# A change to a kernel

A Trainium2 kernel in raw Bass. Each change is traced through the code before it is run; then its result is given, and at the end why.

## The inputs

From the reference program:

~~~python
kernel_name = 'mk_decoder_preln_d1_seqx_r4_af5c03'
~~~

The reference program's inputs, by name, type and shape:

~~~text
x: float32 [8, 256, 512]
ctx_2048: float32 [8, 256, 512]
L0_attn_Wq: float32 [512, 512]
L0_attn_Wkv: float32 [512, 512]
L0_attn_Wo: float32 [512, 512]
L0_attn_bo: float32 [512]
L0_xattn_ssm_kernel: float32 [32, 512]
L0_xattn_D: float32 [32]
L0_ffn_gate_w: float32 [64, 512]
L0_ffn_e_bias: float32 [64]
L0_ffn_w1: float32 [64, 256, 512]
L0_ffn_w2: float32 [64, 512, 256]
L0_ffn_shared_up_w: float32 [1024, 512]
L0_ffn_shared_down_w: float32 [512, 1024]
~~~

## The kernel

This version passes the check below. Parts that the changes do not touch are left out, as marked.

~~~python
import numpy as np
from contextlib import ExitStack
import concourse.bass as bass
from concourse import mybir
P = 128
B, S, D = 8, 256, 512
T = B * S
NT = T // P
DC = D // P
H, KVH, HD = 16, 8, 32
NEG = -1e9
WIN, GLOB = 128, 64
QB = 3
SH, SD = 32, 8
NPAIR = 36
E, K, NG, TKG, CAP, I = 64, 6, 8, 4, 128, 256
SHD = 1024
ROWS = T + P
XW = D + E
EPS = 1e-5
NBANK = 8
class Fills:
    def __init__(self, before, names, times=1):
        self.before, self.at, per = list(before), {}, [0] * NBANK
        for name, bank in names:
            assert name not in self.at, name
            self.at[name] = (bank, per[bank])
            per[bank] += 1
        self.per = per
        self.after = [a + times * b for a, b in zip(before, per)]
    def bank(self, name):
        return self.at[name][0]
    def free(self, name, i=0):
        bank, n = self.at[name]
        return (self.before[bank] + n + 1) + i * self.per[bank]
    def drained(self, name, i=0):
        return self.free(name, i) + 1
    def all_drained(self, bank):
        return self.after[bank] + 1
    def filled(self, name, i=0):
        bank, n = self.at[name]
        return (self.before[bank] + n + 1) + i * self.per[bank]
def program(nc, a, out):
    f32, u32 = mybir.dt.float32, mybir.dt.uint32
    ALU, ACT, AX = mybir.AluOpType, mybir.ActivationFunctionType, mybir.AxisListType
    V, G, A, TE = nc.vector, nc.gpsimd, nc.scalar, nc.tensor
    ds = bass.ds
    toep = nc.dram_tensor("toeplitz_rows", (SH, P + D), f32, kind="Internal").ap()
    xrows = nc.dram_tensor("token_rows", (ROWS, XW), f32, kind="Internal").ap()
    acc = [nc.dram_tensor(f"routed_sum{k}", (ROWS, D), f32, kind="Internal").ap() for k in range(2)]
    ctx = ExitStack()
    with ctx:
        def sb(name, shape, dt=f32):
            return ctx.enter_context(nc.sbuf_tensor(name, shape, dt))
        def sem(name):
            return ctx.enter_context(nc.semaphore(name))
        X = sb("residual", [P, NT, D])
        QT2 = sb("features_T", [P, DC, T])
        x3T = QT2
        ident = sb("ident", [P, P])
        stats1 = sb("stats1", [P, 4, 6])
# ... lines 62 to 68 left out
        zeros = sb("zeros", [P, D])
        kpad = sb("padded_kernels", [SH, P + D])
        dcol = sb("skip_gain", [SH, 1])
        idxU = sb("slot_rows_u32", [P, E + 8], u32)
        idxg = sb("gather_rows", [P, 8], u32)
        idxs = sb("scatter_rows", [P, 2], u32)
        AREA = 34400
        arena = sb("arena", [P, AREA])
        place = [0]
        def carve(shape, at=None, rows=P):
            n = int(np.prod(shape))
            if at is not None:
                place[0] = at
            v = arena[0:rows, place[0]:place[0] + n]
            place[0] += n
            assert place[0] <= AREA, place[0]
            if len(shape) > 1:
                names = "abcde"[:len(shape)]
                v = v.rearrange(f"p ({' '.join(names)}) -> p {' '.join(names)}",
                                **{c: s for c, s in zip(names, shape)})
            return v
# ... lines 90 to 106 left out
        prob = carve([2, KVH, QB, P])
        pT_at = place[0]
        pT = carve([KVH, QB, P])
        negmax = carve([2, KVH, QB])
        rowsum = carve([2, KVH, QB])
        rinv = carve([2, KVH, QB])
        osb = carve([QB, D // 2])
        oT = carve([4, S])
        inv_s = carve([64])
        asum = carve([4])
        edec = carve([4])
        cgate = carve([3])
        tq = carve([3, D], at=pT_at)
        tk = carve([3, D // 2])
        NTR = 4
        O2 = carve([DC, B, S], at=0)
        tring = carve([NTR, D])
        cring = carve([NTR, DC * B, 12])
        kvb = carve([2, DC * B, NPAIR])
        qx = carve([2, DC * B, 12])
        prodb = carve([DC * B, 8, 8])
        assert place[0] <= 18944
        NW = 4
        wring = carve([NW, 2048], at=16896)
        suT = carve([DC, SHD])
        sdT = carve([SHD // P, D])
        gwT = carve([DC, E])
        ebias = carve([E])
        tri = carve([64])
        x3 = carve([2, D], at=8192)
        W = carve([NT, E])
        t1 = carve([NT, E])
        t2 = carve([NT, E])
        t3 = carve([NT, E])
        t4 = carve([NT, E])
        t5 = carve([NT, E])
        g1 = carve([NT, 8])
        g2 = carve([NT, 8])
        m8 = carve([NT, 8])
        cnt = carve([NT])
        assert place[0] <= 16896, place[0]
        rev = carve([T], at=12288, rows=E)
        key = carve([T], rows=E)
# ... lines 150 to 154 left out
        UE = 8
# ... lines 156 to 160 left out
        FG = 2
        fin = carve([2, 2, FG, D], at=0)
        ps = ctx.enter_context(nc.psum_tensor("ps", [P, NBANK, 512], f32))
        full = [sem(f"bank{k}_filled") for k in range(NBANK)]
        empt = [sem(f"bank{k}_drained") for k in range(NBANK)]
# ... lines 166 to 174 left out
        xln_ready = sem("xln_ready")
        bo_added = sem("bo_added")
        asum_ready = sem("asum_ready")
        edec_ready = sem("edec_ready")
        cgate_ready = sem("cgate_ready")
        tq_ready = sem("rope_cos_part_ready")
        rope_ready = sem("rope_ready")
        max_ready = sem("row_max_ready")
        prob_ready = sem("prob_ready")
        stats2_ready = sem("ln2_stats_ready")
        rstd2_ready = sem("ln2_rstd_ready")
        xl2_ready = sem("xl2_ready")
        head_loaded = [sem(f"head_slot{k}_loaded") for k in range(NTR)]
        kv_ready = sem("kv_products_ready")
        qx_ready = sem("q_cyclic_ready")
        ffnw_loaded = sem("ffn_weights_loaded")
        conv_filled = [sem(f"head_slot{k}_multiplied") for k in range(NTR)]
        conv_used = [sem(f"head_slot{k}_products_taken") for k in range(NTR)]
        conv_done = sem("heads_convolved")
        stats3_ready = sem("ln3_stats_ready")
        rstd3_ready = sem("ln3_rstd_ready")
        x3_ready = [sem(f"x3_slot{k}_ready") for k in range(2)]
        x3_written = [sem(f"x3_slot{k}_written") for k in range(2)]
        score_ready = sem("exp_logits_ready")
        sel_ready = sem("selection_ready")
        rev_ready = sem("token_keys_ready")
        gates_ready = sem("gates_ready")
        gates_written = sem("gates_written")
        idxf_ready = sem("slot_tokens_ready")
        idx_ready = sem("slot_rows_ready")
        hid_ready = sem("shared_hidden_ready")
        wexp_loaded = [sem(f"expert_weights_slot{k}_loaded") for k in range(NW)]
        xg_loaded = [sem(f"gathered_slot{k}_loaded") for k in range(UE)]
        hsq_ready = sem("expert_hidden_ready")
        y_filled = [sem(f"expert_out_slot{k}_filled") for k in range(UE)]
        y_ready = [sem(f"expert_rows{k}_ready") for k in range(2)]
        y_added = [sem(f"expert_rows{k}_added") for k in range(2)]
# ... lines 212 to 218 left out
        def rot(*fills):
            for f in fills:
                names.append((f, 4 + turn[0] % 4))
                turn[0] += 1
        def scores(b, c):
            names.extend(((("s", b, c, g), g) for g in range(4)))
# ... lines 225 to 232 left out
        scores(1, 1)
        rot(*[("pv", 0, q) for q in range(QB)])
        rot(*[("pT", 1, 0, q) for q in range(QB)])
        rot(("mean", 0), *[("oT", 0, c) for c in range(2)])
        rot(*[("pT", 1, 1, q) for q in range(QB)])
        rot(*[("wo", 0, h) for h in range(2)])
        rot(*[("pv", 1, q) for q in range(QB)])
        rot(("mean", 1), *[("oT", 1, c) for c in range(2)])
        rot(*[("wo", 1, h) for h in range(2)])
        ORDER_A = [x for x, _ in names]
        FA = Fills([0] * NBANK, names, 4)
        FQ = Fills(FA.after, [(("x2T", t), 4 + t % 4) for t in range(NT)])
        names = [(("o", t), t % 4) for t in range(NT)] + [(("x3T", t), t % 2) for t in range(NT)]
        names += [(("logit", 0), 2), (("logit", 1), 3)]
        names += [(("selT", q), 4 + q) for q in range(4)] + [(("idxT",), 7)]
        FC = Fills(FQ.after, names)
        names = []
        for c in range(4):
            names += [(("up", c, j), j % 4) for j in range(SHD // P)]
            names += [(("dn", c, j), 4 + j % 2) for j in range(4)]
        FS = Fills(FC.after, names)
        FE = Fills(FS.after, [(("xgT", s), s % 2) for s in range(UE)] + [(("h", s), 2 + s % 2) for s in range(UE)],
                   E // UE)
        block = ctx.enter_context(nc.Block())
        @block.sync
        def _(sp):
            for s in (*empt, *conv_used, *conv_filled, *y_filled, *y_ready, hsq_ready):
                sp.sem_inc(s, 1)
            sp.sem_inc(scatter_landed, 2)
            sp.sem_inc(x_loaded, 16)
            with sp.Fori(0, 4) as i:
                sp.wait_ge(x_loaded, i * 16 + 16)
                sp.dma_start(X[:, ds(i * 4, 4), :],
                             a["x"][ds(i * (4 * P), 4 * P), :].rearrange("(t p) d -> p t d", p=P)).then_inc(x_loaded, 16)
            sp.wait_ge(w_loaded, 16 * 6)
            sp.wait_ge(consts_ready, 1)
            for t in range(ROWS // P):
                for k in range(2):
                    sp.dma_start(acc[k][t * P:(t + 1) * P, :], zeros[:]).then_inc(zero_written, 16)
            sp.dma_start(xrows[T:ROWS, 0:D], zeros[:]).then_inc(zero_written, 16)
            sp.dma_start(xrows[T:ROWS, D:XW], zeros[:, 0:E]).then_inc(zero_written, 16)
            sp.wait_ge(xl2_ready, NT)
            for k in range(4, 8):
                sp.wait_ge(empt[k], FQ.all_drained(k))
            sp.wait_ge(toep_written, 16)
            toep_v = bass.AP(toep.tensor, 1, [[P + D, SH], [1, P], [1, D]])
            with sp.Fori(0, SH // NTR) as i:
                for s in range(NTR):
                    sp.wait_ge(conv_filled[s], i + 1)
                    sp.wait_ge(toep_written, 16)
                    sp.dma_start(tring[:, s:s + 1, :], toep_v[ds(i * NTR + s, 1), :, :].rearrange("h p d -> p h d"))\
                      .then_inc(head_loaded[s], 16)
                    sp.dma_start(cring[:, s, :, :].rearrange("p m i -> p (m i)"),
                                 a["ctxE"][ds((i * NTR + s) * P, P), :]).then_inc(head_loaded[s], 16)
            for t in range(NT):
                sp.wait_ge(x3_ready[t % 2], t // 2 + 1)
                sp.dma_start(xrows[t * P:(t + 1) * P, 0:D], x3[:, t % 2, :]).then_inc(x3_written[t % 2], 16)
            sp.wait_ge(gates_ready, 1)
            sp.dma_start(xrows[0:T, D:XW].rearrange("(t p) c -> p t c", p=P), W).then_inc(gates_written, 16)
            with sp.Fori(0, E // UE) as i:
                for s in range(UE):
                    sp.wait_ge(y_filled[(s - NW) % UE], i + (s // NW + 1))
                    sp.wait_ge(gates_ready, 1)
                    sp.dma_start(wring[:, s % NW, :], a["wexp"][ds((i * UE + s) * P, P), :])\
                      .then_inc(wexp_loaded[s % NW], 16)
            for k in range(2):
# ... lines 299 to 315 left out
        def _(pool):
# ... lines 317 to 323 left out
            G.affine_select(out=ident[:], in_=ident[:], compare_op=ALU.not_equal, fill=1.0, base=0,
                            pattern=[[-1, P]], channel_multiplier=1).then_inc(consts_ready, 1)
            pool.wait_ge(small_loaded, 32)
            G.tensor_tensor(kpad[:, P:P + 1], kpad[:, P:P + 1], dcol[:], ALU.add).then_inc(pad_ready, 1)
            pool.wait_ge(w_loaded, 16 * 6)
            with pool.Fori(0, 4) as i:
                pool.wait_ge(stats_ready, i + 1)
                G.tensor_tensor(rstd1[:], meanvar1[:, :, 1], eps[:, 0:4], ALU.add)
                G.drain()
                G.tensor_tensor(rstd1[:], rstd1[:], minus_half[:, 0:4], ALU.pow).then_inc(rstd_ready, 1)
                pool.wait_ge(xln_ready, i * 4 + 4)
                G.tensor_tensor(X[:, ds(i * 4, 4), :], X[:, ds(i * 4, 4), :],
                                bo.unsqueeze(1).broadcast_to((P, 4, D)), ALU.add).then_inc(bo_added, 1)
                for m in range(3):
                    cos = rope[:, min(m, 1), 0, :]
                    kfill = ("kmix",) if m == 0 else ("kv", m - 1)
                    pool.wait_ge(empt[FA.bank(kfill)], FA.drained(kfill, i))
                    pool.wait_ge(empt[FA.bank(("q", m))], FA.drained(("q", m), i))
                    G.tensor_tensor(tk[:, m, :].rearrange("p (h d) -> p h d", d=HD),
                                    ks[:, m, :].rearrange("p (h d) -> p h d", d=HD),
                                    cos.unsqueeze(1).broadcast_to((P, KVH, HD)), ALU.mult)
                    G.tensor_tensor(tq[:, m, :].rearrange("p (h d) -> p h d", d=HD),
                                    qs[:, m, :].rearrange("p (h d) -> p h d", d=HD),
                                    cos.unsqueeze(1).broadcast_to((P, H, HD)), ALU.mult).then_inc(tq_ready, 1)
            pool.wait_ge(stats2_ready, 1)
            G.tensor_tensor(rstd[:], meanvar[:, :, 1], eps[:], ALU.add)
            G.drain()
            G.tensor_tensor(rstd[:], rstd[:], minus_half[:], ALU.pow).then_inc(rstd2_ready, 1)
            qv = QT2[:].rearrange("p l (b s) -> p (l b) s", b=B)
            for k in range(4, 8):
                pool.wait_ge(empt[k], FQ.all_drained(k))
            with pool.Fori(0, SH // NTR) as i:
                for s in range(NTR):
                    h = i * NTR + s
                    pool.wait_ge(conv_used[(s + 2) % NTR], i + (s // 2 + 1))
                    G.tensor_copy(qx[:, s % 2, :, 0:SD], qv[:, :, ds(h * SD, SD)])
                    G.tensor_copy(qx[:, s % 2, :, SD:12], qv[:, :, ds(h * SD, 4)]).then_inc(qx_ready, 1)
                    pool.wait_ge(head_loaded[s], i * 32 + 32)
                    c = cring[:, s, :, :]
                    G.tensor_tensor(kvb[:, s % 2, :, 0:32].rearrange("p m (d i) -> p m d i", d=4),
                                    c[:, :, 0:SD].unsqueeze(2).broadcast_to((P, DC * B, 4, SD)),
                                    bass.AP(c.tensor, c.offset, [list(c.ap[0]), [12, DC * B], [1, 4], [1, SD]]),
                                    ALU.mult)
                    G.tensor_tensor(kvb[:, s % 2, :, 32:36], c[:, :, 0:4], c[:, :, 4:8], ALU.mult)\
                     .then_inc(kv_ready, 1)
            pool.wait_ge(stats3_ready, 1)
            G.tensor_tensor(rstd[:], meanvar[:, :, 1], eps[:], ALU.add)
            G.drain()
            G.tensor_tensor(rstd[:], rstd[:], minus_half[:], ALU.pow).then_inc(rstd3_ready, 1)
            pool.wait_ge(sel_ready, 1)
            G.iota(rev, [[-1, T]], base=T, channel_multiplier=0, allow_small_or_imprecise_dtypes=True)
            G.iota(slotno, [[1, P]], base=0, channel_multiplier=0, allow_small_or_imprecise_dtypes=True)\
             .then_inc(rev_ready, 1)
            for c in range(4):
                for j in range(SHD // P):
                    pool.wait_ge(empt[FS.bank(("up", c, j))], FS.drained(("up", c, j)))
                    G.tensor_tensor(hid[:, c % 2, j, :], hid[:, c % 2, j, :], hid[:, c % 2, j, :], ALU.mult)\
                     .then_inc(hid_ready, 1)
            for k in range(2):
                pool.wait_ge(x3_written[k], 16 * (NT // 2))
            pool.wait_ge(gates_written, 16)
            pool.wait_ge(zero_written, 16 * (2 * (ROWS // P) + 2))
            pool.wait_ge(idx_ready, 1)
            def gather(s):
                pool.indirect_dma_start(xg[:, s, :], None, xrows, bass.IndirectOffsetOnAxis(ap=idxg[:, s:s + 1], axis=0))\
                    .then_inc(xg_loaded[s], 16)
            def scatter(s, i):
                pool.wait_ge(y_ready[s % 2], i * (UE // 2) + (s // 2 + 2))
                pool.sem_inc(scatters_begun, 1)
                pool.indirect_dma_start(acc[s % 2], bass.IndirectOffsetOnAxis(ap=idxs[:, s % 2:s % 2 + 1], axis=0),
                                        ysb[:, s % 2, :], None, compute_op=ALU.add).then_inc(y_added[s % 2], 16)
            def landed(s, i):
                pool.wait_ge(y_added[s % 2], i * (8 * UE) + (16 * (s // 2) + 16))
                pool.sem_inc(scatter_landed, 1)
            last = E // UE - 1
            for s in range(UE):
                gather(s)
            scatter(0, 0)
            with pool.Fori(0, last) as i:
                for s in range(UE):
                    scatter((s + 1) % UE, i + (s + 1) // UE)
# ... lines 405 to 411 left out
        def _(act):
            def load(dst, name, s):
                act.dma_start(dst, a[name]).then_inc(s, 16)
            load(wq, "wq", w_loaded)
            load(kpad[:, P:], "kern", small_loaded)
# ... lines 417 to 421 left out
            load(wo, "wo", w_loaded)
            act.wait_ge(pad_ready, 1)
            act.dma_start(toep[:], kpad[:]).then_inc(toep_written, 16)
            def evacuate(fills, name, i, dst, src, scale=None):
                bank = fills.bank(name)
                act.wait_ge(full[bank], fills.filled(name, i))
                kw = {} if scale is None else {"scale": scale}
                A.activation(dst, src, ACT.Copy, **kw).then_inc(empt[bank], 1)
            def quad(bank, rows=P):
                return ps[0:rows, bank, :].rearrange("p (c t) -> p c t", c=4)
            def exps(b, c, i):
                act.wait_ge(max_ready, i * 4 + 2 * b + c + 1)
                for g in range(4):
                    for q in range(QB):
                        k = 4 * c + g
                        ins = A.activation(prob[:, b, k, q, :], prob[:, b, k, q, :], ACT.Exp,
                                           bias=negmax[:, b, k, q:q + 1], scale=1.0,
                                           accum_out=rowsum[:, b, k, q:q + 1])
                ins.then_inc(prob_ready, 1)
            def probs_T(b, c, q, i):
                name = ("pT", b, c, q)
                evacuate(FA, name, i, pT[:, 4 * c:4 * c + 4, q, :], quad(FA.bank(name)))
            def attended_T(b, i):
                for c in range(2):
                    name = ("oT", b, c)
                    evacuate(FA, name, i,
                             oT[:, 2 * c:2 * c + 2, 64:S].rearrange("p r (q t) -> p q r t", q=QB),
                             ps[:, FA.bank(name), 0:3 * P].rearrange("p (q r t) -> p q r t", q=QB, r=2))
            with act.Fori(0, 4) as i:
                for u in range(4):
                    name = ("xT", u)
                    src = quad(FA.bank(name))
                    if u == 2:
                        act.wait_ge(full[FA.bank(name)], FA.filled(name, i))
                        A.activation(xlnT[:, :, 1, 64:P], src[:, :, 0:64], ACT.Copy)
                        A.activation(xlnT[:, :, 1, 0:64], src[:, :, 64:P], ACT.Copy).then_inc(empt[FA.bank(name)], 1)
                    else:
                        evacuate(FA, name, i, xlnT[:, :, {0: 0, 1: 2, 3: 3}[u], :], src)
                act.wait_ge(asum_ready, i + 1)
                A.activation(edec, asum, ACT.Exp, scale=-1.0).then_inc(edec_ready, 1)
                act.wait_ge(cgate_ready, i + 1)
                for m in range(3):
                    evacuate(FA, ("q", m), i, qs[:, m, :], ps[:, FA.bank(("q", m)), :], scale=cgate[:, m:m + 1])
# ... lines 465 to 468 left out
                bank = FA.bank(("kT", 0))
                act.wait_ge(full[bank], FA.filled(("kT", 0), i))
                for b in range(2):
                    A.activation(kT[:, b, :, 0:64],
                                 ps[:, bank, 0:2 * P].rearrange("p (c t) -> p c t", c=2)[:, :, b * 64:b * 64 + 64],
                                 ACT.Copy)
                A.activation(kT[:, 0, :, 64:192], ps[:, bank, 2 * P:4 * P].rearrange("p (c t) -> p c t", c=2),
                             ACT.Copy).then_inc(empt[bank], 1)
                evacuate(FA, ("kT", 1), i, kT[:, 1, :, 64:192],
                         ps[:, FA.bank(("kT", 1)), 0:2 * P].rearrange("p (c t) -> p c t", c=2))
# ... lines 479 to 482 left out
                exps(1, 0, i)
                probs_T(0, 1, 0, i)
                probs_T(0, 1, 2, i)
                exps(1, 1, i)
                probs_T(1, 0, 0, i)
                probs_T(1, 0, 2, i)
                attended_T(0, i)
                probs_T(1, 1, 0, i)
                probs_T(1, 1, 2, i)
                attended_T(1, i)
            for t in range(NT):
                name = ("x2T", t)
                evacuate(FQ, name, 0, QT2[:, :, t * P:(t + 1) * P], quad(FQ.bank(name)))
            load(suT, "suT", ffnw_loaded)
            load(sdT, "sdT", ffnw_loaded)
            load(gwT, "gwT", ffnw_loaded)
            load(ebias, "ebias", ffnw_loaded)
            load(tri, "tri", ffnw_loaded)
            for t in range(NT):
                name = ("x3T", t)
                evacuate(FC, name, 0, x3T[:, :, t * P:(t + 1) * P], quad(FC.bank(name)))
            for k in range(2):
                act.wait_ge(full[2 + k], FC.filled(("logit", k)))
                A.activation(t1[:, 8 * k:8 * k + 8, :], ps[:, 2 + k, :].rearrange("p (t e) -> p t e", e=E),
                             ACT.Exp, scale=-1.0).then_inc(empt[2 + k], 1)
            for c in range(4):
                for j in range(SHD // P):
                    bank = FS.bank(("up", c, j))
                    if c >= 2 and j == 0:
                        act.wait_ge(full[FS.bank(("dn", c - 2, 3))], FS.filled(("dn", c - 2, 3)))
                    act.wait_ge(full[bank], FS.filled(("up", c, j)))
                    A.activation(hid[:, c % 2, j, :], ps[:, bank, :], ACT.Relu).then_inc(empt[bank], 1)
            with act.Fori(0, E // UE) as i:
                for s in range(UE):
                    evacuate(FE, ("xgT", s), i, xgT[:, s % 2, :, :], quad(FE.bank(("xgT", s))))
                    bank = FE.bank(("h", s))
                    act.wait_ge(full[bank], FE.filled(("h", s), i))
                    act.wait_ge(hsq_ready, i * UE + max(s, 1))
                    A.activation(hrel[:, s % 2, :, :].rearrange("p c t -> p (c t)"), ps[:, bank, 0:2 * P], ACT.Relu)\
                     .then_inc(empt[bank], 1)
        @block.vector
        def _(dve):
            def heads(v):
                return v.rearrange("p (h d) -> p h d", d=HD)
            def scores_out(b, c, i):
                for g in range(4):
                    bank = FA.bank(("s", b, c, g))
                    dve.wait_ge(full[bank], FA.filled(("s", b, c, g), i))
                    V.scalar_tensor_tensor(prob[:, b, 4 * c + g, :, :].rearrange("p q k -> p (q k)"),
                                           ps[:, bank, 0:QB * P], 1.0 / np.sqrt(HD).astype(np.float32).item(),
                                           bias[:, 4 * c + g, :, :].rearrange("p q k -> p (q k)"),
                                           op0=ALU.mult, op1=ALU.add).then_inc(empt[bank], 1)
                V.drain()
                V.tensor_reduce(negmax[:, b, 4 * c:4 * c + 4, :], prob[:, b, 4 * c:4 * c + 4, :, :],
                                axis=AX.X, op=ALU.max, negate=True).then_inc(max_ready, 1)
            def probs_T(b, c, i):
                name = ("pT", b, c, 1)
                bank = FA.bank(name)
                dve.wait_ge(full[bank], FA.filled(name, i))
                V.tensor_copy(pT[:, 4 * c:4 * c + 4, 1, :], ps[:, bank, :].rearrange("p (g t) -> p g t", g=4))\
                 .then_inc(empt[bank], 1)
            def inverse_sums(b, i):
                dve.wait_ge(prob_ready, i * 4 + 2 * b + 2)
                V.reciprocal(rinv[:, b, :, :], rowsum[:, b, :, :])
                V.drain()
            def attended(b, i):
                for q in range(QB):
                    bank = FA.bank(("pv", b, q))
                    dve.wait_ge(full[bank], FA.filled(("pv", b, q), i))
                    V.tensor_tensor(heads(osb[:, q, :]), heads(ps[:, bank, 0:D // 2]),
                                    rinv[:, b, :, q:q + 1].broadcast_to((P, KVH, HD)), ALU.mult)\
                     .then_inc(empt[bank], 1)
            def mean_rows(b, i):
                bank = FA.bank(("mean", b))
                dve.wait_ge(full[bank], FA.filled(("mean", b), i))
                V.tensor_copy(oT[:, :, 0:64].rearrange("p (c r) t -> p c r t", c=2),
                              ps[:, bank, 0:P].rearrange("p (c t) -> p c t", c=2).unsqueeze(2)
                              .broadcast_to((P, 2, 2, 64))).then_inc(empt[bank], 1)
            def project(b, i):
                for h in range(2):
                    bank = FA.bank(("wo", b, h))
                    if b == 0 and h == 0:
                        dve.wait_ge(bo_added, i + 1)
                    dve.wait_ge(full[bank], FA.filled(("wo", b, h), i))
                    xt = X[:, ds(i * 4 + (2 * b + h), 1), :].rearrange("p t d -> p (t d)")
                    V.tensor_tensor(xt, xt, ps[:, bank, :], ALU.add).then_inc(empt[bank], 1)
                V.drain()
                for h in range(2):
                    V.bn_stats(stats[:, ds(i * 4 + (2 * b + h), 1), :].rearrange("p t d -> p (t d)"),
                               X[:, ds(i * 4 + (2 * b + h), 1), :].rearrange("p t d -> p (t d)"))
            dve.wait_ge(w_loaded, 16 * 6)
            with dve.Fori(0, 4) as i:
                dve.wait_ge(x_loaded, i * 16 + 32)
                for u in range(4):
                    V.bn_stats(stats1[:, u, :], X[:, ds(i * 4 + u, 1), :].rearrange("p t d -> p (t d)"))
                V.drain()
                for u in range(4):
# ... lines 580 to 582 left out
                for u in range(4):
                    V.tensor_scalar(xln[:, u, :], X[:, ds(i * 4 + u, 1), :].rearrange("p t d -> p (t d)"),
                                    meanvar1[:, u, 0:1], rstd1[:, u:u + 1], ALU.subtract, ALU.mult)\
                     .then_inc(xln_ready, 1)
                V.drain()
                V.tensor_reduce(asum, xln, axis=AX.X, op=ALU.add, apply_absolute_value=True).then_inc(asum_ready, 1)
                dve.wait_ge(edec_ready, i + 1)
                V.tensor_scalar(edec, edec, 1.0, None, ALU.add)
# ... lines 591 to 610 left out
                for m in range(3):
# ... lines 612 to 615 left out
                    for src, dst, n in ((ks, kr, KVH), (qs, qr, H)):
                        for lo, hi in ((0, 16), (16, 0)):
                            V.tensor_tensor(heads(dst[:, m, :])[:, :, lo:lo + 16], heads(src[:, m, :])[:, :, hi:hi + 16],
                                            sin[:, lo:lo + 16].unsqueeze(1).broadcast_to((P, n, 16)), ALU.mult)
                    V.drain()
                    dve.wait_ge(tq_ready, i * 3 + m + 1)
# ... lines 622 to 631 left out
                probs_T(1, 0, i)
                mean_rows(0, i)
                probs_T(1, 1, i)
                project(0, i)
                inverse_sums(1, i)
                attended(1, i)
                mean_rows(1, i)
                project(1, i)
            V.drain()
            for t in range(NT):
                ins = V.bn_aggr(meanvar[:, t, :], stats[:, t, :])
            ins.then_inc(stats2_ready, 1)
            dve.wait_ge(rstd2_ready, 1)
            for t in range(NT):
                if t >= 4:
                    dve.wait_ge(full[FQ.bank(("x2T", t - 4))], FQ.filled(("x2T", t - 4)))
                V.tensor_scalar(xl2[:, t % 4, :], X[:, t, :], meanvar[:, t, 0:1], rstd[:, t:t + 1],
                                ALU.subtract, ALU.mult).then_inc(xl2_ready, 1)
            pr = prodb.rearrange("p (l b) j k -> p l b j k", l=DC)
            with dve.Fori(0, SH // NTR) as i:
                for s in range(NTR):
                    k0 = 4 * (s % 2)
                    dve.wait_ge(conv_filled[s], i + 2)
                    dve.wait_ge(qx_ready, i * NTR + s + 1)
                    y = ps[:, k0:k0 + DC, 0:B * NPAIR].rearrange("p l (b n) -> p l b n", n=NPAIR)
                    q = qx[:, s % 2, :, :].rearrange("p (l b) j -> p l b j", l=DC)
                    for d in range(4):
                        V.tensor_tensor(pr[:, :, :, :, d], y[:, :, :, 8 * d:8 * d + 8], q[:, :, :, d:d + 8], ALU.mult)
                        if d:
                            V.tensor_tensor(pr[:, :, :, d:8, 3 + d], y[:, :, :, 8 * d:8 * d + 8 - d],
                                            q[:, :, :, 0:8 - d], ALU.mult)
                            V.tensor_tensor(pr[:, :, :, 0:d, 3 + d], y[:, :, :, 8 * d + 8 - d:8 * d + 8],
                                            q[:, :, :, 8 - d:8], ALU.mult)
                    V.tensor_tensor(pr[:, :, :, 0:4, 7], y[:, :, :, 32:36], q[:, :, :, 4:8], ALU.mult)
                    V.tensor_tensor(pr[:, :, :, 4:8, 7], y[:, :, :, 32:36], q[:, :, :, 0:4], ALU.mult)\
                     .then_inc(conv_used[s], 1)
                    V.drain()
                    V.tensor_reduce(O2.rearrange("p l b s -> p (l b) s")[:, :, ds((i * NTR + s) * SD, SD)],
                                    prodb, axis=AX.X, op=ALU.add).then_inc(conv_done, 1)
                    V.drain()
            for t in range(NT):
                bank = FC.bank(("o", t))
                dve.wait_ge(full[bank], FC.filled(("o", t)))
                V.tensor_tensor(X[:, t, :], X[:, t, :], ps[:, bank, :], ALU.add).then_inc(empt[bank], 1)
                V.drain()
                V.bn_stats(stats[:, t, :], X[:, t, :])
            V.drain()
            for t in range(NT):
                ins = V.bn_aggr(meanvar[:, t, :], stats[:, t, :])
            ins.then_inc(stats3_ready, 1)
            dve.wait_ge(rstd3_ready, 1)
            for t in range(NT):
                if t >= 2:
                    dve.wait_ge(full[FC.bank(("x3T", t - 2))], FC.filled(("x3T", t - 2)))
                    dve.wait_ge(x3_written[t % 2], 16 * (t // 2))
                V.tensor_scalar(x3[:, t % 2, :], X[:, t, :], meanvar[:, t, 0:1], rstd[:, t:t + 1],
                                ALU.subtract, ALU.mult).then_inc(x3_ready[t % 2], 1)
            dve.wait_ge(ffnw_loaded, 16 * 5)
            for k in range(2):
# ... lines 691 to 734 left out
            V.drain()
            V.tensor_tensor(t4, t4, tri.unsqueeze(1).broadcast_to(tile64), ALU.mult)
            V.drain()
            V.tensor_tensor(t3, t3, t4, ALU.add)
            V.drain()
            V.tensor_reduce(g2, gt3, axis=AX.X, op=ALU.add)
            V.drain()
            V.tensor_scalar(g2, g2, TKG - 0.5, None, ALU.is_lt)
            V.drain()
            V.tensor_scalar(g1, g2, 1e30, -1e30, ALU.mult, ALU.add)
            V.tensor_tensor(t3.rearrange("p t (g e) -> p (t g) e", e=8), v,
                            g2.rearrange("p t g -> p (t g)").unsqueeze(2).broadcast_to((P, NP8, 8)), ALU.mult)
            V.drain()
            V.tensor_tensor(t3.rearrange("p t (g e) -> p (t g) e", e=8), t3.rearrange("p t (g e) -> p (t g) e", e=8),
# ... lines 749 to 756 left out
            V.drain()
            V.tensor_reduce(cnt, t4, axis=AX.X, op=ALU.add)
            V.tensor_tensor_scan(t2.rearrange("p t e -> p (t e)"), W.rearrange("p t e -> p (t e)"), flat5, 0.0,
                                 ALU.mult, ALU.add)
            V.drain()
            V.tensor_scalar(cnt, cnt, -1.0, K + 0.5, ALU.mult, ALU.add)
            V.drain()
            V.tensor_tensor(t2, t2, cnt.unsqueeze(2).broadcast_to(tile64), ALU.is_lt)
            V.drain()
            V.tensor_tensor(t2, t2, t5, ALU.mult)
            V.drain()
            V.tensor_tensor(t2, t2, t4, ALU.add).then_inc(sel_ready, 1)
            V.drain()
            V.tensor_tensor(W, t2, t1, ALU.mult)
            V.drain()
            V.tensor_reduce(cnt, W, axis=AX.X, op=ALU.add)
            V.drain()
            V.tensor_scalar(cnt, cnt, 1e-20, None, ALU.add)
            V.drain()
            V.reciprocal(cnt, cnt)
            V.drain()
            V.tensor_tensor(W, W, cnt.unsqueeze(2).broadcast_to(tile64), ALU.mult)
            V.drain()
            V.tensor_scalar(W, W, 2.5, None, ALU.mult).then_inc(gates_ready, 1)
            V.drain()
            dve.wait_ge(rev_ready, 1)
            for q in range(4):
                bank = FC.bank(("selT", q))
                dve.wait_ge(full[bank], FC.filled(("selT", q)))
                V.tensor_tensor(key[:, q * 512:(q + 1) * 512], ps[0:E, bank, :], rev[:, q * 512:(q + 1) * 512],
                                ALU.mult).then_inc(empt[bank], 1)
            V.drain()
            def best_keys(lo, hi):
                for r in range(lo, hi):
                    V.max(kvals[:, 8 * r:8 * r + 8], key)
                    V.drain()
                    if r < CAP // 8 - 1:
                        V.match_replace(key, kvals[:, 8 * r:8 * r + 8], key, 0.0)
                        V.drain()
            def shared_out(c):
                for j in range(4):
                    bank = FS.bank(("dn", c, j))
                    dve.wait_ge(full[bank], FS.filled(("dn", c, j)))
                    V.tensor_tensor(X[:, 4 * c + j, :], X[:, 4 * c + j, :], ps[:, bank, :], ALU.add)\
                     .then_inc(empt[bank], 1)
# ... lines 802 to 840 left out
        def _(pe):
            def fill(fills, name, i=0):
                bank = fills.bank(name)
                pe.wait_ge(empt[bank], fills.free(name, i))
                return bank
            def product(out_ap, pairs):
                for n, (lhsT, rhs) in enumerate(pairs):
                    ins = TE.matmul(out_ap, lhsT, rhs, start=(n == 0), stop=(n == len(pairs) - 1))
                return ins
            def probs_T(b, c, i):
                pe.wait_ge(prob_ready, i * 4 + 2 * b + c + 1)
                for q in range(QB):
                    bank = fill(FA, ("pT", b, c, q), i)
                    for g in range(4):
                        ins = TE.transpose(ps[:, bank, g * P:(g + 1) * P], prob[:, b, 4 * c + g, q, :], ident[:])
                    ins.then_inc(full[bank], 1)
            def scores(b, c, i):
                for g in range(4):
                    bank = fill(FA, ("s", b, c, g), i)
                    rows = slice(32 * g, 32 * g + 32)
                    for q in range(QB):
                        m, half = (0, b) if q == 0 else (1 + b, q - 1)
                        keys = (kT[rows, b, c, 64:192],
                                kT[rows, b, c, :].rearrange("p (n t) -> p n t", t=64)[:, 0:3:2, :],
                                kT[rows, b, c, 0:P])[q]
                        ins = TE.matmul(ps[:, bank, q * P:(q + 1) * P],
                                        qT[rows, m, half, 2 * c:2 * c + 2, :], keys, start=True, stop=True)
                    ins.then_inc(full[bank], 1)
            def attend(b, i):
                for c in range(2):
                    for q in range(QB):
                        name = ("pT", b, c, q)
                        pe.wait_ge(empt[FA.bank(name)], FA.drained(name, i))
                for q in range(QB):
                    bank = fill(FA, ("pv", b, q), i)
                    for k in range(KVH):
                        ins = TE.matmul(ps[:, bank, k * HD:(k + 1) * HD], pT[:, k, q, :],
                                        vkey[:, b, q, k * HD:(k + 1) * HD], start=True, stop=True)
                    ins.then_inc(full[bank], 1)
            def mean_rows(b, i):
                bank = fill(FA, ("mean", b), i)
                for c in range(2):
                    ins = product(ps[:, bank, c * 64:(c + 1) * 64],
                                  [(vlo[:, b, c * P:(c + 1) * P], inv_s), (vkey[:, b, 0, c * P:(c + 1) * P], inv_s)])
                ins.then_inc(full[bank], 1)
            def attended_T(b, i):
                for q in range(QB):
                    name = ("pv", b, q)
                    pe.wait_ge(empt[FA.bank(name)], FA.drained(name, i))
                for c in range(2):
                    bank = fill(FA, ("oT", b, c), i)
                    for q in range(QB):
                        ins = TE.transpose(ps[:, bank, q * P:(q + 1) * P], osb[:, q, c * P:(c + 1) * P], ident[:])
                    ins.then_inc(full[bank], 1)
            def project(b, i):
                for name in (("mean", b), ("oT", b, 0), ("oT", b, 1)):
                    pe.wait_ge(empt[FA.bank(name)], FA.drained(name, i))
                for h in range(2):
                    bank = fill(FA, ("wo", b, h), i)
                    product(ps[:, bank, :], [(oT[:, k, h * P:(h + 1) * P], wo[:, k, :]) for k in range(4)])\
                        .then_inc(full[bank], 1)
            pe.wait_ge(consts_ready, 1)
            pe.wait_ge(w_loaded, 16 * 6)
            with pe.Fori(0, 4) as i:
                for u in range(4):
                    pe.wait_ge(xln_ready, i * 4 + u + 1)
# ... lines 907 to 960 left out
            for t in range(NT):
                pe.wait_ge(xl2_ready, t + 1)
                bank = fill(FQ, ("x2T", t))
                for c in range(DC):
                    ins = TE.transpose(ps[:, bank, c * P:(c + 1) * P], xl2[:, t % 4, c * P:(c + 1) * P], ident[:])
                ins.then_inc(full[bank], 1)
            for k in range(NBANK):
                pe.wait_ge(empt[k], FQ.all_drained(k))
            with pe.Fori(0, SH // NTR) as i:
                for s in range(NTR):
                    pe.wait_ge(head_loaded[s], i * 32 + 32)
                    pe.wait_ge(kv_ready, i * NTR + s + 1)
                    pe.wait_ge(conv_used[(s + 2) % NTR], i + (s // 2 + 1))
                    for lt in range(DC):
                        ins = product(ps[:, 4 * (s % 2) + lt, 0:B * NPAIR],
                                      [(tring[:, s, (lt - mt) * P:(lt - mt + 1) * P],
                                        kvb[:, s % 2, mt * B:(mt + 1) * B, :].rearrange("p b n -> p (b n)"))
                                       for mt in range(lt + 1)])
                    ins.then_inc(conv_filled[s], 1)
            pe.wait_ge(conv_done, SH)
            for t in range(NT):
                bank = fill(FC, ("o", t))
                at = (t % 2) * P
                for c in range(DC):
                    ins = TE.transpose(ps[:, bank, c * P:(c + 1) * P], O2[:, c, t // 2, at:at + P], ident[:])
                ins.then_inc(full[bank], 1)
            def logits(t):
                name = ("x3T", t)
                pe.wait_ge(empt[FC.bank(name)], FC.drained(name))
                bank = fill(FC, ("logit", t // 8))
                ins = product(ps[:, bank, (t % 8) * E:(t % 8 + 1) * E],
                              [(x3T[:, c, t * P:(t + 1) * P], gwT[:, c, :]) for c in range(DC)])
                if t % 8 == 7:
                    ins.then_inc(full[bank], 1)
            pe.wait_ge(ffnw_loaded, 16 * 5)
            for t in range(NT):
                pe.wait_ge(x3_ready[t % 2], t // 2 + 1)
                bank = fill(FC, ("x3T", t))
# ... lines 999 to 1004 left out
            def shared_up(c):
                for j in range(SHD // P):
                    bank = fill(FS, ("up", c, j))
                    product(ps[:, bank, :], [(suT[:, k, j * P:(j + 1) * P], x3T[:, k, c * 512:(c + 1) * 512])
                                             for k in range(DC)]).then_inc(full[bank], 1)
            def shared_down(c):
                pe.wait_ge(hid_ready, (c + 1) * (SHD // P))
                for j in range(4):
                    bank = fill(FS, ("dn", c, j))
                    product(ps[:, bank, :], [(hid[:, c % 2, k, j * P:(j + 1) * P], sdT[:, k, :])
                                             for k in range(SHD // P)]).then_inc(full[bank], 1)
# ... lines 1016 to 1032 left out
            def tokens_T(s, i):
                pe.wait_ge(xg_loaded[s], i * 16 + 16)
                bank = fill(FE, ("xgT", s), i)
                for c in range(DC):
                    ins = TE.transpose(ps[:, bank, c * P:(c + 1) * P], xg[:, s, c * P:(c + 1) * P], ident[:])
                ins.then_inc(full[bank], 1)
            def hidden(s, i):
                pe.wait_ge(empt[FE.bank(("xgT", s))], FE.drained(("xgT", s), i))
                pe.wait_ge(wexp_loaded[s % NW], i * (16 * UE // NW) + (16 * (s // NW) + 16))
                bank = fill(FE, ("h", s), i)
                for j in range(2):
                    ins = product(ps[:, bank, j * P:(j + 1) * P],
                                  [(wring[:, s % NW, c * I + j * P:c * I + (j + 1) * P], xgT[:, s % 2, c, :])
                                   for c in range(DC)])
                ins.then_inc(full[bank], 1)
            def outputs(s, i):
                pe.wait_ge(hsq_ready, i * UE + (s + 2))
                pe.wait_ge(y_ready[s % 2], i * (UE // 2) + (s // 2 + 1))
                product(ps[:, 4 + s % 2, :], [(hsq[:, s % 2, j, :], wring[:, s % NW, DC * I + j * D:DC * I + (j + 1) * D])
                                              for j in range(2)]).then_inc(y_filled[s], 1)
            for k in (4, 5):
                pe.wait_ge(empt[k], FS.all_drained(k))
            tokens_T(0, 0)
            tokens_T(1, 0)
            hidden(0, 0)
            last = E // UE - 1
            with pe.Fori(0, last) as i:
                for s in range(UE):
                    tokens_T((s + 2) % UE, i + (s + 2) // UE)
# ... lines 1062 to 1069 left out
def constants():
# ... lines 1071 to 1088 left out
    tri = np.tile((np.arange(8)[None, :] < np.arange(8)[:, None]).astype(f).reshape(1, 64), (P, 1))
    return rope, bias, tri
def kernel(x, ctx_2048, L0_attn_Wq, L0_attn_Wkv, L0_attn_Wo, L0_attn_bo, L0_xattn_ssm_kernel, L0_xattn_D,
# ... lines 1092 to 1094 left out
    C = np.ascontiguousarray
# ... lines 1096 to 1116 left out
    aps = {n: nc.dram_tensor(n, v.shape, mybir.dt.from_np(v.dtype), kind="ExternalInput").ap()
           for n, v in arrays.items()}
    out = nc.dram_tensor("out", (T, D), mybir.dt.float32, kind="ExternalOutput").ap()
# ... lines 1120 to 1123 left out
~~~

## The check

Each version is built for the chip and then run in the instruction-level simulator with its race detector on. The run must end, and the outputs must be finite and agree with the reference within bounds. A version can fail by a data race, a semaphore race, a deadlock, NaN or inf, wrong values, a read of memory that it has not written, or a refusal by the build. The simulator fills memory that was never written with NaN and refuses most reads of bytes that still belong to an earlier tile.

## Change 1, to the kernel above

~~~diff
--- before.py
+++ after.py
@@ -124,8 +124,9 @@
         cring = carve([NTR, DC * B, 12])
         kvb = carve([2, DC * B, NPAIR])
         qx = carve([2, DC * B, 12])
-        prodb = carve([DC * B, 8, 8])
-        assert place[0] <= 18944
+        prodb = carve([2, DC * B, 8, 8])
+        halfsum = carve([2, 2 * B, 8, 4])
+        assert place[0] <= 25088
         NW = 4
         wring = carve([NW, 2048], at=16896)
         suT = carve([DC, SHD])
@@ -190,6 +191,7 @@
         ffnw_loaded = sem("ffn_weights_loaded")
         conv_filled = [sem(f"head_slot{k}_multiplied") for k in range(NTR)]
         conv_used = [sem(f"head_slot{k}_products_taken") for k in range(NTR)]
+        half_ready = sem("head_half_sums_ready")
         conv_done = sem("heads_convolved")
         stats3_ready = sem("ln3_stats_ready")
         rstd3_ready = sem("ln3_rstd_ready")
@@ -259,6 +261,7 @@
             for s in (*empt, *conv_used, *conv_filled, *y_filled, *y_ready, hsq_ready):
                 sp.sem_inc(s, 1)
             sp.sem_inc(scatter_landed, 2)
+            sp.sem_inc(conv_done, 2)
             sp.sem_inc(x_loaded, 16)
             with sp.Fori(0, 4) as i:
                 sp.wait_ge(x_loaded, i * 16 + 16)
@@ -349,16 +352,15 @@
             G.tensor_tensor(rstd[:], meanvar[:, :, 1], eps[:], ALU.add)
             G.drain()
             G.tensor_tensor(rstd[:], rstd[:], minus_half[:], ALU.pow).then_inc(rstd2_ready, 1)
-            qv = QT2[:].rearrange("p l (b s) -> p (l b) s", b=B)
-            for k in range(4, 8):
-                pool.wait_ge(empt[k], FQ.all_drained(k))
+            def half_sums(s, i):
+                pool.wait_ge(conv_used[s], i + 2)
+                pv = prodb[:, s % 2, 2 * B:, :, :].rearrange("p m j k -> p (m j) k")
+                G.tensor_tensor(halfsum[:, s % 2].rearrange("p m j k -> p (m j) k"), pv[:, :, 0:4], pv[:, :, 4:8],
+                                ALU.add).then_inc(half_ready, 1)
             with pool.Fori(0, SH // NTR) as i:
                 for s in range(NTR):
-                    h = i * NTR + s
-                    pool.wait_ge(conv_used[(s + 2) % NTR], i + (s // 2 + 1))
-                    G.tensor_copy(qx[:, s % 2, :, 0:SD], qv[:, :, ds(h * SD, SD)])
-                    G.tensor_copy(qx[:, s % 2, :, SD:12], qv[:, :, ds(h * SD, 4)]).then_inc(qx_ready, 1)
                     pool.wait_ge(head_loaded[s], i * 32 + 32)
+                    pool.wait_ge(conv_filled[(s + 2) % NTR], i + (s // 2 + 1))
                     c = cring[:, s, :, :]
                     G.tensor_tensor(kvb[:, s % 2, :, 0:32].rearrange("p m (d i) -> p m d i", d=4),
                                     c[:, :, 0:SD].unsqueeze(2).broadcast_to((P, DC * B, 4, SD)),
@@ -366,6 +368,9 @@
                                     ALU.mult)
                     G.tensor_tensor(kvb[:, s % 2, :, 32:36], c[:, :, 0:4], c[:, :, 4:8], ALU.mult)\
                      .then_inc(kv_ready, 1)
+                    if s:
+                        half_sums(s - 1, i)
+                half_sums(NTR - 1, i)
             pool.wait_ge(stats3_ready, 1)
             G.tensor_tensor(rstd[:], meanvar[:, :, 1], eps[:], ALU.add)
             G.drain()
@@ -498,6 +503,14 @@
             load(gwT, "gwT", ffnw_loaded)
             load(ebias, "ebias", ffnw_loaded)
             load(tri, "tri", ffnw_loaded)
+            A.drain()
+            qv = QT2[:].rearrange("p l (b s) -> p (l b) s", b=B)
+            with act.Fori(0, SH // NTR) as i:
+                for s in range(NTR):
+                    h = i * NTR + s
+                    act.wait_ge(conv_used[(s + 2) % NTR], i + (s // 2 + 1))
+                    A.activation(qx[:, s % 2, :, 0:SD], qv[:, :, ds(h * SD, SD)], ACT.Copy)
+                    A.activation(qx[:, s % 2, :, SD:12], qv[:, :, ds(h * SD, 4)], ACT.Copy).then_inc(qx_ready, 1)
             for t in range(NT):
                 name = ("x3T", t)
                 evacuate(FC, name, 0, x3T[:, :, t * P:(t + 1) * P], quad(FC.bank(name)))
@@ -647,28 +660,36 @@
                     dve.wait_ge(full[FQ.bank(("x2T", t - 4))], FQ.filled(("x2T", t - 4)))
                 V.tensor_scalar(xl2[:, t % 4, :], X[:, t, :], meanvar[:, t, 0:1], rstd[:, t:t + 1],
                                 ALU.subtract, ALU.mult).then_inc(xl2_ready, 1)
-            pr = prodb.rearrange("p (l b) j k -> p l b j k", l=DC)
+            def head_products(s, i):
+                dve.wait_ge(conv_filled[s], i + 2)
+                dve.wait_ge(qx_ready, i * NTR + s + 1)
+                dve.wait_ge(conv_done, i * NTR + s + 1)
+                y = ps[:, 4 * (s % 2):4 * (s % 2) + DC, 0:B * NPAIR].rearrange("p l (b n) -> p l b n", n=NPAIR)
+                q = qx[:, s % 2, :, :].rearrange("p (l b) j -> p l b j", l=DC)
+                pr = prodb[:, s % 2].rearrange("p (l b) j k -> p l b j k", l=DC)
+                for d in range(4):
+                    V.tensor_tensor(pr[:, :, :, :, d], y[:, :, :, 8 * d:8 * d + 8], q[:, :, :, d:d + 8], ALU.mult)
+                    if d:
+                        V.tensor_tensor(pr[:, :, :, d:8, 3 + d], y[:, :, :, 8 * d:8 * d + 8 - d],
+                                        q[:, :, :, 0:8 - d], ALU.mult)
+                        V.tensor_tensor(pr[:, :, :, 0:d, 3 + d], y[:, :, :, 8 * d + 8 - d:8 * d + 8],
+                                        q[:, :, :, 8 - d:8], ALU.mult)
+                V.tensor_tensor(pr[:, :, :, 0:4, 7], y[:, :, :, 32:36], q[:, :, :, 4:8], ALU.mult)
+                V.tensor_tensor(pr[:, :, :, 4:8, 7], y[:, :, :, 32:36], q[:, :, :, 0:4], ALU.mult)\
+                 .then_inc(conv_used[s], 1)
+            def head_sums(s, i):
+                dve.wait_ge(conv_used[s], i + 2)
+                o = O2.rearrange("p l b s -> p (l b) s")[:, :, ds((i * NTR + s) * SD, SD)]
+                V.tensor_reduce(o[:, 0:2 * B, :], prodb[:, s % 2, 0:2 * B], axis=AX.X, op=ALU.add)
+                dve.wait_ge(half_ready, i * NTR + s + 1)
+                V.tensor_reduce(o[:, 2 * B:, :], halfsum[:, s % 2], axis=AX.X, op=ALU.add).then_inc(conv_done, 1)
             with dve.Fori(0, SH // NTR) as i:
-                for s in range(NTR):
-                    k0 = 4 * (s % 2)
-                    dve.wait_ge(conv_filled[s], i + 2)
-                    dve.wait_ge(qx_ready, i * NTR + s + 1)
-                    y = ps[:, k0:k0 + DC, 0:B * NPAIR].rearrange("p l (b n) -> p l b n", n=NPAIR)
-                    q = qx[:, s % 2, :, :].rearrange("p (l b) j -> p l b j", l=DC)
-                    for d in range(4):
-                        V.tensor_tensor(pr[:, :, :, :, d], y[:, :, :, 8 * d:8 * d + 8], q[:, :, :, d:d + 8], ALU.mult)
-                        if d:
-                            V.tensor_tensor(pr[:, :, :, d:8, 3 + d], y[:, :, :, 8 * d:8 * d + 8 - d],
-                                            q[:, :, :, 0:8 - d], ALU.mult)
-                            V.tensor_tensor(pr[:, :, :, 0:d, 3 + d], y[:, :, :, 8 * d + 8 - d:8 * d + 8],
-                                            q[:, :, :, 8 - d:8], ALU.mult)
-                    V.tensor_tensor(pr[:, :, :, 0:4, 7], y[:, :, :, 32:36], q[:, :, :, 4:8], ALU.mult)
-                    V.tensor_tensor(pr[:, :, :, 4:8, 7], y[:, :, :, 32:36], q[:, :, :, 0:4], ALU.mult)\
-                     .then_inc(conv_used[s], 1)
-                    V.drain()
-                    V.tensor_reduce(O2.rearrange("p l b s -> p (l b) s")[:, :, ds((i * NTR + s) * SD, SD)],
-                                    prodb, axis=AX.X, op=ALU.add).then_inc(conv_done, 1)
-                    V.drain()
+                head_products(0, i)
+                for s in range(1, NTR):
+                    head_products(s, i)
+                    head_sums(s - 1, i)
+                head_sums(NTR - 1, i)
+            V.drain()
             for t in range(NT):
                 bank = FC.bank(("o", t))
                 dve.wait_ge(full[bank], FC.filled(("o", t)))
@@ -977,7 +998,7 @@
                                         kvb[:, s % 2, mt * B:(mt + 1) * B, :].rearrange("p b n -> p (b n)"))
                                        for mt in range(lt + 1)])
                     ins.then_inc(conv_filled[s], 1)
-            pe.wait_ge(conv_done, SH)
+            pe.wait_ge(conv_done, SH + 2)
             for t in range(NT):
                 bank = fill(FC, ("o", t))
                 at = (t % 2) * P
~~~

### Trace

1. The diff, hunk by hunk.
 - Arena: `prodb` becomes two slots, `halfsum` is new, and the assert goes from 18944 to 25088.
 - Semaphores: `half_ready` is added. `conv_done` gets `sp.sem_inc(conv_done, 2)`.
 - GpSimd: the `empt` 4..7 waits and the `qx` copies go. `kvb` now waits on `conv_filled[(s + 2) % NTR]`. `half_sums` is added.
 - ScalarE: `A.drain()` and a loop writing `qx` from `QT2`.
 - VectorE: `head_products` and `head_sums` are staggered by one head, and most drains go.
 - TensorE: the wait becomes `conv_done, SH + 2`.

2. Arena, in fp32 words: O2 0..8192, `tring` to 10240, `cring` to 11776, `kvb` to 14080, `qx` to 14848, `prodb` (2*32*64 = 4096) to 18944, `halfsum` (2*16*8*4 = 1024) to 19968. The assert holds. The next carve has its own `at=16896`, so later addresses do not shift. `wring` occupies 16896..25088 and `suT` starts at 25088, so the loads that ScalarE issues before its new loop miss the new buffers. Can `wring` land while `prodb` or `halfsum` is live? Its DMA waits `gates_ready`, which VectorE raises long after its conv loop and `V.drain()`. The GpSimd reads of `prodb` finish before then, because VectorE waited `half_ready`.

3. Do older tenants of 14848..19968 remain in use? Part of the earlier carving is left out. The first `prodb` write waits `conv_filled[0] >= 2`, so TensorE has passed `FQ.all_drained` on every bank, finished all `xl2` transposes and computed head 0. The attention work of every engine lies behind that chain: GpSimd's rstd2 feeds VectorE's `xl2`, which feeds TensorE and then ScalarE. The first `halfsum` write comes later still. Whatever printed attention tenant was there is dead.

4. GpSimd lost its own wait on `empt` 4..7. Can it write `kvb` early? It now waits `head_loaded[s] >= 32` first. SP issues those DMAs only after its own `sp.wait_ge(empt[k], FQ.all_drained(k))` for k 4..7, so the ordering is inherited. Both 16s are needed for 32, and the slot's next pair is issued only after its `conv_filled` reaches the following value, so partial increments cannot mix.

5. `kvb` reuse. Head n = 4i+s writes slot s%2, last read by TensorE for head n-2. `conv_filled` starts at 1 from SP.
 - n=0: [2] >= 1. n=1: [3] >= 1.
 - n=2: [0] >= 2, meaning head 0 is multiplied.
 - n=4: i=1, s=0, [2] >= 2, head 2 done.
 - n=31: i=7, s=3, [1] >= 9, which is 1 plus eight trips, head 29 done.
 This is the exact reader. `cring` reload for n+4 waits the matmul of n, which waited `kv_ready` n+1, so the GpSimd read is over.

6. `qx` on ScalarE. First write at n=0 waits only `conv_used[2] >= 1`. Is words 14080..14848 free? ScalarE has just waited `full` for all sixteen x2T fills, so TensorE is past every `xl2` read and attention matmul, and the chain in step 3 covers VectorE and GpSimd. Its own `QT2` writes come before `A.drain()`, so the same-engine read is fenced. Slot reuse: n=2 waits `conv_used[0] >= 2`, products of head 0 taken; n=31 waits `conv_used[1] >= 9`, head 29. `qx_ready` rises once per head on the second activation; the Trainium skill states that ScalarE's queue is strict FIFO ("PSUM — Partial Sum Buffer"), and the two writes cover columns 0:8 and 8:12. Reads and writes are fp32 SBUF, legal there. The later `x3T` writes into the same memory lie behind `full` of x3T, downstream of all 32 heads.

7. `conv_done` as a gate. SP puts in 2 and each `head_sums` adds 1. Head n waits n+1, meaning sums of 0..n-2.
 - Products 0 waits 1 and products 1 waits 2, both met by SP.
 - Sums 0 gives 3. Products 2 waits 3. Sums 1 gives 4. Products 3 waits 4. Sums 2 and 3 give 6.
 - Products 4 waits 5 against 6 available.
 - Products 31 waits 32: sums 0..29 were issued, giving 32.
 Could SP's and VectorE's increments be confused? VectorE increments only after passing the wait for 1, so SP's single add of 2 always comes first. The final value is 34, which equals `SH + 2`.

8. Read after write on `prodb`. The Trainium skill warns that VectorE's pipeline DRAIN does not make a same-engine read-after-write safe ("VectorE: DVE Perf Modes") and that a semaphore does. The explicit drain is gone, but `head_sums` has `dve.wait_ge(conv_used[s], i + 2)`: head 0 gives 1+1 = 2, head 31 gives 9 for i+2 = 9. GpSimd's `half_sums` holds the same wait. Each is tied to the last product of that head, in strict FIFO. The products fill k 0..3, 4..6 by the two d pieces, and 7 by two halves, so no element is unwritten.

9. Overwrite hazards. `prodb[s%2]` for head n needs the reduce and the GpSimd add of n-2 finished. The second reduce waits `half_ready >= n-1` for that head and then raises `conv_done`, which head n waits. `halfsum[s%2]` for n is written after products n, which waited sums n-2, so its old reader has finished.

10. `half_sums` shapes: `prodb[:, s % 2, 2 * B:]` is 16x8x8, flattened to 128x8; columns 0:4 plus 4:8 make 128x4, matching `halfsum`'s slot. Reduction over 4 gives 16x8 for `o[:, 2 * B:, :]`, and the other reduce covers rows 0..15. All eight terms count once. Each lane works on its own partitions, so the warning about Pool cores reading another core's partitions does not apply. No PSUM operand reaches GpSimd.

11. Is there a wait cycle? GpSimd issues kv0, kv1, half0, kv2, half1, kv3, half2, half3, kv4. VectorE issues prod0, prod1, sum0, prod2, sum1, prod3, sum2, sum3. half0 needs prod0, which needs matmul 0 (kv0 only) and qx 0. kv2 needs matmul 0. prod1 needs kv1, already issued. half3 needs prod3, which needs kv3, issued before it. kv4 then follows; matmul 4 needs prod2. ScalarE depends only on `conv_used`. Across the loop edge nothing needs a later item of its own queue.

12. PSUM: TensorE for n waits products n-2 before reusing its four banks, unchanged. The "o" fills wait 34, after every bank read by VectorE. O2 words are written by both reduces before the increment. `x3` at 8192 is written well past the last `tring` read.

13. Nothing found breaks. The riskiest new access is the unfenced VectorE reduce of `prodb` alongside GpSimd's read and the two-slot reuse; it closes on `dve.wait_ge(conv_used[s], i + 2)` and `dve.wait_ge(conv_done, i * NTR + s + 1)`. What remains is the left-out arena lines. The forecast is a pass.

Verdict before the run: it passes the check (chance of passing: 88 in 100).

### Result

The version passed the check.

## Why change 1 passed

A near version failed with a data race:

~~~text
RaceCondition: Single-core race (core 0)
READ(features_T) without proper synchronization with prior op WRITE(features_T) which is Activation instruction #330, but this READ is only synchronized with Activation instructions through #329.
Prior Instruction I-964 : ACT Activation wait:S[bank4_filled]>=48 out=[dt.float32@features_T_set+1536:[[8192, 128], [2048, 4], [1, 128]]] in=[dt.float32@ps_set+2048:[[4096, 128], [1, 512]], 0, 1, 0] func=ActivationFunctionType.Copy  update:S[bank4_drained]++1
[cut]
~~~

From that version to this one:

~~~diff
--- before.py
+++ after.py
@@ -504,4 +504,5 @@
             load(ebias, "ebias", ffnw_loaded)
             load(tri, "tri", ffnw_loaded)
+            A.drain()
             qv = QT2[:].rearrange("p l (b s) -> p (l b) s", b=B)
             with act.Fori(0, SH // NTR) as i:
~~~

The riskiest handover is `QT2`. ScalarE now both writes it in the x2T evacuations and reads it in `A.activation(qx[:, s % 2, :, 0:SD], qv[...], ACT.Copy)`. The GpSimd version of that copy sat behind `pool.wait_ge(empt[k], FQ.all_drained(k))` for k 4..7, and those waits are gone. `A.drain()` takes their place: it follows all sixteen evacuations and precedes the first read.

The near version lacks exactly that line. Its message names the write at offset 1536, which is 12 * 128, so x2T tile 12 on bank 4. The read was ordered only through #329, which fits tile 11. TensorE's fill of tile 15 waits for tile 11's drain of bank 7, and ScalarE then waits for that fill. Tiles 12 to 15 had no such path. The reader is cut off in the message; it is likely the first `qx` copy, since `conv_used[2] >= 1` is met by SP's increment alone.

The rule comes from the message: queue order on one engine does not order a read after a write there. The Trainium skill supports it with stale same-engine reads measured on trn2, including a ScalarE accumulator output used as the next op's `scale`. The two-slot `prodb` reuse is kept by `conv_used`, `half_ready` and `conv_done`, all of which recount correctly.

The trace in hindsight. Step 6 decided the case by naming the fence: "Its own `QT2` writes come before `A.drain()`, so the same-engine read is fenced". Steps 7 to 9 closed the other real risk, with 2 + 30 = 32 for head 31 and a final 34. Step 13 ranked the `prodb` reduce as riskiest, although the run on record broke at the `QT2` read. Step 3, and step 6 where it leans on it, rest partly on left-out arena lines, and step 13 says so; the pass settles that doubt for the simulator only.

To carry over. When a copy moves onto the engine that produced its source, check that the cross-engine waits removed with it are replaced by a drain or a completion wait after the last producing write, because queue order alone does not cover the final writes.
